# A scratch write on the Pool queue ahead of each expert-output accumulate DMA

A Trainium2 kernel in raw Bass, reviewed for correctness before it was run.

## The reference

~~~python
import numpy as np
import jax
import jax.numpy as jnp
def _softmax(x, axis=-1):
    return jax.nn.softmax(x, axis=axis)
def _gelu(x):
    return jax.nn.gelu(x, approximate=True)
def _silu(x):
    return jax.nn.silu(x)
def _sigmoid(x):
    return jax.nn.sigmoid(x)
def _layernorm(x, axis=-1, eps=1e-05):
    m = jnp.mean(x, axis=axis, keepdims=True)
    v = jnp.var(x, axis=axis, keepdims=True)
    return (x - m) / jnp.sqrt(v + eps)
def _scatter_add(tgt, idx, src, axis=0):
    return tgt.at[idx].add(src)
def _segment_sum(src, seg, n):
    return jax.ops.segment_sum(src, seg, n)
kernel_name = 'mk_flamingo_gated_d2_seqx_r4_0b75fa'
def setup_inputs(seed: int=0):
    np.random.seed(seed)
    _w = jnp.asarray
    def _rec_inputs():
        import jax
        import jax.numpy as jnp
        _rk = jax.random.key(seed)
        x = 7.22e-05 + 1 * jax.random.normal(jax.random.fold_in(_rk, 1), (2, 1024, 256), jnp.float32)
        _lenS = 1024 - jax.random.randint(jax.random.fold_in(_rk, 7), (2,), 0, max(1, 1024 // 4) + 1, jnp.int32)
        _lenS2 = 77 - jax.random.randint(jax.random.fold_in(_rk, 8), (2,), 0, max(1, 77 // 4) + 1, jnp.int32)
        _ctx_1024P = jax.random.normal(jax.random.fold_in(_rk, 11), (2, 16, 256), jnp.float32)
        _ctx_1024c = jax.random.dirichlet(jax.random.fold_in(_rk, 511), 0.3 * jnp.ones((16,), jnp.float32), (2, 77))
        _ctx_1024t = jnp.einsum('bsk,bkd->bsd', _ctx_1024c, _ctx_1024P)
        _ctx_1024t = _ctx_1024t * jax.lax.rsqrt(jnp.mean(jnp.square(_ctx_1024t)) + 1e-12) * 0.953939
        ctx_1024 = 4.13588e-05 + 0.999923 * (_ctx_1024t + 0.3 * jax.random.normal(jax.random.fold_in(_rk, 611), (2, 77, 256), jnp.float32))
        _validS = jnp.arange(1024)[None, :] < _lenS[:, None]
        _validS2 = jnp.arange(77)[None, :] < _lenS2[:, None]
        _causal = jnp.tril(jnp.ones((1024, 1024), dtype=bool))
        mask_BxSxS2_bk1 = jnp.broadcast_to(_validS2[:, None, :], (2, 1024, 77))
        mask_BxS2_bk1 = jnp.broadcast_to(_validS2[:, :], (2, 77))
        _g = jax.random.normal(jax.random.fold_in(_rk, 9001), (2, 2), jnp.float32)
        _g = jnp.sign(_g) * jnp.maximum(jnp.abs(_g), 1.0) + (_g == 0) * 1.0
        g_xattn = _g[0]
        g_ffn = _g[1]
        return (x, ctx_1024, mask_BxSxS2_bk1, mask_BxS2_bk1, g_xattn, g_ffn)
    x, ctx_1024, mask_BxSxS2_bk1, mask_BxS2_bk1, g_xattn, g_ffn = _rec_inputs()
    def _L0_xattn_setup():
        import jax, jax.numpy as jnp
        import numpy as np
        HIDDEN = 256
        NUM_HEADS = 16
        DK = 64
        DV = 64
        NEG_INF = -1000000000.0
        key = jax.random.key(seed)
        ks = jax.random.split(key, 12)
        B, S = (4, 512)
        scale = 0.02
        return {'q_hidden_inputs': jax.random.normal(ks[0], (B, S, HIDDEN), dtype=jnp.float32), 'k_hidden_inputs': jax.random.normal(ks[1], (B, S, HIDDEN), dtype=jnp.float32), 'v_hidden_inputs': jax.random.normal(ks[2], (B, S, HIDDEN), dtype=jnp.float32), 'mask': jax.random.randint(ks[3], (B, S, S), 0, 2) > 0, 'wq': jax.random.normal(ks[4], (NUM_HEADS, HIDDEN, DK), dtype=jnp.float32) * scale, 'bq': jax.random.normal(ks[5], (NUM_HEADS, DK), dtype=jnp.float32) * scale, 'wk': jax.random.normal(ks[6], (NUM_HEADS, HIDDEN, DK), dtype=jnp.float32) * scale, 'bk': jax.random.normal(ks[7], (NUM_HEADS, DK), dtype=jnp.float32) * scale, 'wv': jax.random.normal(ks[8], (NUM_HEADS, HIDDEN, DV), dtype=jnp.float32) * scale, 'bv': jax.random.normal(ks[9], (NUM_HEADS, DV), dtype=jnp.float32) * scale, 'wo': jax.random.normal(ks[10], (NUM_HEADS * DV, HIDDEN), dtype=jnp.float32) * scale, 'bo': jax.random.normal(ks[11], (HIDDEN,), dtype=jnp.float32) * scale}
    _L0_xattn_all = _L0_xattn_setup()
    _L0_xattn_in = {k: v for k, v in _L0_xattn_all.items() if k in ('wq', 'bq', 'wk', 'bk', 'wv', 'bv', 'wo', 'bo')}
    del _L0_xattn_all
    def _L0_ffn_setup():
        import jax, jax.numpy as jnp
        import numpy as np
        B, S, DIM = (4, 1024, 256)
        BASE_COUPLING = 0.1
        NUM_CYCLES = 3
        def _gelu(x):
            return jax.nn.gelu(x, approximate=False)
        def _coupling_net(h, w1, b1, w2, b2, w3, b3, w4, b4):
            h = _gelu(h @ w1 + b1)
            h = _gelu(h @ w2 + b2)
            h = _gelu(h @ w3 + b3)
            return jax.nn.sigmoid(h @ w4 + b4)
        def _global_net(h, w1, b1, w2, b2, w3, b3):
            h = _gelu(h @ w1 + b1)
            h = _gelu(h @ w2 + b2)
            return jax.nn.sigmoid(h @ w3 + b3)
        def _twist(x):
            o_r, o_i, p_r, p_i = jnp.split(x, 4, axis=-1)
            return jnp.concatenate([p_r, -p_i, -o_r, o_i], axis=-1)
        key = jax.random.key(seed)
        ks = jax.random.split(key, 9)
        d = DIM
        def w(k, fan_in, fan_out):
            return jax.random.normal(k, (fan_in, fan_out), dtype=jnp.float32) / np.sqrt(fan_in).astype(np.float32)
        inp = {'x': jax.random.normal(ks[0], (B, S, d), dtype=jnp.float32)}
        cn_dims = [(d, d), (d, d // 2), (d // 2, d // 4), (d // 4, 1)]
        for i, (a, b) in enumerate(cn_dims):
            inp[f'cn_w{i + 1}'] = w(ks[1 + i], a, b)
            inp[f'cn_b{i + 1}'] = jnp.zeros((b,), dtype=jnp.float32)
        gc_dims = [(d, d // 2), (d // 2, d // 4), (d // 4, 1)]
        for i, (a, b) in enumerate(gc_dims):
            inp[f'gc_w{i + 1}'] = w(ks[5 + i], a, b)
            inp[f'gc_b{i + 1}'] = jnp.zeros((b,), dtype=jnp.float32)
        inp['adaptive_range'] = jnp.full((1,), 0.2, dtype=jnp.float32)
        return inp
    _L0_ffn_all = _L0_ffn_setup()
    _L0_ffn_in = {k: v for k, v in _L0_ffn_all.items() if k in ('cn_w1', 'cn_b1', 'cn_w2', 'cn_b2', 'cn_w3', 'cn_b3', 'cn_w4', 'cn_b4', 'gc_w1', 'gc_b1', 'gc_w2', 'gc_b2', 'gc_w3', 'gc_b3', 'adaptive_range')}
    del _L0_ffn_all
    def _L1_xattn_setup():
        import jax, jax.numpy as jnp
        import numpy as np
        B, S, T, D, H = (4, 512, 512, 256, 16)
        HD = D // H
        key = jax.random.key(seed)
        ks = jax.random.split(key, 7)
        src = jax.random.normal(ks[0], (B, S, D), dtype=jnp.float32)
        tgt = jax.random.normal(ks[1], (B, T, D), dtype=jnp.float32)
        attention_mask = jax.random.bernoulli(ks[2], 0.9, (B, S))
        scale = 1.0 / np.sqrt(D)
        Wq = jax.random.normal(ks[3], (D, D), dtype=jnp.float32) * scale
        Wk = jax.random.normal(ks[4], (D, D), dtype=jnp.float32) * scale
        Wv = jax.random.normal(ks[5], (D, D), dtype=jnp.float32) * scale
        Wo = jax.random.normal(ks[6], (D, D), dtype=jnp.float32) * scale
        return {'src': src, 'tgt': tgt, 'attention_mask': attention_mask, 'Wq': Wq, 'Wk': Wk, 'Wv': Wv, 'Wo': Wo}
    _L1_xattn_all = _L1_xattn_setup()
    _L1_xattn_in = {k: v for k, v in _L1_xattn_all.items() if k in ('Wq', 'Wk', 'Wv', 'Wo')}
    del _L1_xattn_all
    def _L1_ffn_setup():
        import jax, jax.numpy as jnp
        import numpy as np
        D_MODEL = 256
        NUM_EXPERTS = 8
        HIDDEN = 512
        TOP_K = 2
        SHARED_HIDDEN = 512
        BATCH, SEQ = (4, 512)
        key = jax.random.key(seed)
        ks = jax.random.split(key, 8)
        s = 1.0 / np.sqrt(D_MODEL)
        sh = 1.0 / np.sqrt(HIDDEN)
        return {'x': jax.random.normal(ks[0], (BATCH, SEQ, D_MODEL), dtype=jnp.float32), 'w_router': jax.random.normal(ks[1], (D_MODEL, NUM_EXPERTS), dtype=jnp.float32) * s, 'w1': jax.random.normal(ks[2], (NUM_EXPERTS, D_MODEL, HIDDEN), dtype=jnp.float32) * s, 'w3': jax.random.normal(ks[3], (NUM_EXPERTS, D_MODEL, HIDDEN), dtype=jnp.float32) * s, 'w2': jax.random.normal(ks[4], (NUM_EXPERTS, HIDDEN, D_MODEL), dtype=jnp.float32) * sh, 'ws1': jax.random.normal(ks[5], (D_MODEL, SHARED_HIDDEN), dtype=jnp.float32) * s, 'ws3': jax.random.normal(ks[6], (D_MODEL, SHARED_HIDDEN), dtype=jnp.float32) * s, 'ws2': jax.random.normal(ks[7], (SHARED_HIDDEN, D_MODEL), dtype=jnp.float32) * sh}
    _L1_ffn_all = _L1_ffn_setup()
    _L1_ffn_in = {k: v for k, v in _L1_ffn_all.items() if k in ('w_router', 'w1', 'w3', 'w2', 'ws1', 'ws3', 'ws2')}
    del _L1_ffn_all
    return {'x': x, 'ctx_1024': ctx_1024, 'mask_BxSxS2_bk1': mask_BxSxS2_bk1, 'mask_BxS2_bk1': mask_BxS2_bk1, 'g_xattn': g_xattn, 'g_ffn': g_ffn, 'L0_xattn_wq': _L0_xattn_in['wq'], 'L0_xattn_bq': _L0_xattn_in['bq'], 'L0_xattn_wk': _L0_xattn_in['wk'], 'L0_xattn_bk': _L0_xattn_in['bk'], 'L0_xattn_wv': _L0_xattn_in['wv'], 'L0_xattn_bv': _L0_xattn_in['bv'], 'L0_xattn_wo': _L0_xattn_in['wo'], 'L0_xattn_bo': _L0_xattn_in['bo'], 'L0_ffn_cn_w1': _L0_ffn_in['cn_w1'], 'L0_ffn_cn_b1': _L0_ffn_in['cn_b1'], 'L0_ffn_cn_w2': _L0_ffn_in['cn_w2'], 'L0_ffn_cn_b2': _L0_ffn_in['cn_b2'], 'L0_ffn_cn_w3': _L0_ffn_in['cn_w3'], 'L0_ffn_cn_b3': _L0_ffn_in['cn_b3'], 'L0_ffn_cn_w4': _L0_ffn_in['cn_w4'], 'L0_ffn_cn_b4': _L0_ffn_in['cn_b4'], 'L0_ffn_gc_w1': _L0_ffn_in['gc_w1'], 'L0_ffn_gc_b1': _L0_ffn_in['gc_b1'], 'L0_ffn_gc_w2': _L0_ffn_in['gc_w2'], 'L0_ffn_gc_b2': _L0_ffn_in['gc_b2'], 'L0_ffn_gc_w3': _L0_ffn_in['gc_w3'], 'L0_ffn_gc_b3': _L0_ffn_in['gc_b3'], 'L0_ffn_adaptive_range': _L0_ffn_in['adaptive_range'], 'L1_xattn_Wq': _L1_xattn_in['Wq'], 'L1_xattn_Wk': _L1_xattn_in['Wk'], 'L1_xattn_Wv': _L1_xattn_in['Wv'], 'L1_xattn_Wo': _L1_xattn_in['Wo'], 'L1_ffn_w_router': _L1_ffn_in['w_router'], 'L1_ffn_w1': _L1_ffn_in['w1'], 'L1_ffn_w3': _L1_ffn_in['w3'], 'L1_ffn_w2': _L1_ffn_in['w2'], 'L1_ffn_ws1': _L1_ffn_in['ws1'], 'L1_ffn_ws3': _L1_ffn_in['ws3'], 'L1_ffn_ws2': _L1_ffn_in['ws2']}
def reference(x, ctx_1024, mask_BxSxS2_bk1, mask_BxS2_bk1, g_xattn, g_ffn, L0_xattn_wq, L0_xattn_bq, L0_xattn_wk, L0_xattn_bk, L0_xattn_wv, L0_xattn_bv, L0_xattn_wo, L0_xattn_bo, L0_ffn_cn_w1, L0_ffn_cn_b1, L0_ffn_cn_w2, L0_ffn_cn_b2, L0_ffn_cn_w3, L0_ffn_cn_b3, L0_ffn_cn_w4, L0_ffn_cn_b4, L0_ffn_gc_w1, L0_ffn_gc_b1, L0_ffn_gc_w2, L0_ffn_gc_b2, L0_ffn_gc_w3, L0_ffn_gc_b3, L0_ffn_adaptive_range, L1_xattn_Wq, L1_xattn_Wk, L1_xattn_Wv, L1_xattn_Wo, L1_ffn_w_router, L1_ffn_w1, L1_ffn_w3, L1_ffn_w2, L1_ffn_ws1, L1_ffn_ws3, L1_ffn_ws2):
    import jax
    import jax.numpy as jnp
    def _L0_xattn_ref(q_hidden_inputs, k_hidden_inputs, v_hidden_inputs, mask, wq, bq, wk, bk, wv, bv, wo, bo):
        import jax, jax.numpy as jnp
        import numpy as np
        HIDDEN = 256
        NUM_HEADS = 16
        DK = 64
        DV = 64
        NEG_INF = -1000000000.0
        q = jnp.einsum('bsd,hdk->bhsk', q_hidden_inputs, wq) + bq[None, :, None, :]
        k = jnp.einsum('bsd,hdk->bhsk', k_hidden_inputs, wk) + bk[None, :, None, :]
        v = jnp.einsum('bsd,hdv->bhsv', v_hidden_inputs, wv) + bv[None, :, None, :]
        scores = jnp.einsum('bhsk,bhtk->bhst', q, k) / jnp.sqrt(jnp.float32(DK))
        scores = jnp.where(mask[:, None, :, :], scores, NEG_INF)
        attn = jax.nn.softmax(scores, axis=-1)
        out = jnp.einsum('bhst,bhtv->bhsv', attn, v)
        B, H, Sq, Dv = out.shape
        out = jnp.transpose(out, (0, 2, 1, 3)).reshape(B, Sq, H * Dv)
        return out @ wo + bo
    def _L0_ffn_ref(x, cn_w1, cn_b1, cn_w2, cn_b2, cn_w3, cn_b3, cn_w4, cn_b4, gc_w1, gc_b1, gc_w2, gc_b2, gc_w3, gc_b3, adaptive_range):
        import jax, jax.numpy as jnp
        import numpy as np
        B, S, DIM = (4, 1024, 256)
        BASE_COUPLING = 0.1
        NUM_CYCLES = 3
        def _gelu(x):
            return jax.nn.gelu(x, approximate=False)
        def _coupling_net(h, w1, b1, w2, b2, w3, b3, w4, b4):
            h = _gelu(h @ w1 + b1)
            h = _gelu(h @ w2 + b2)
            h = _gelu(h @ w3 + b3)
            return jax.nn.sigmoid(h @ w4 + b4)
        def _global_net(h, w1, b1, w2, b2, w3, b3):
            h = _gelu(h @ w1 + b1)
            h = _gelu(h @ w2 + b2)
            return jax.nn.sigmoid(h @ w3 + b3)
        def _twist(x):
            o_r, o_i, p_r, p_i = jnp.split(x, 4, axis=-1)
            return jnp.concatenate([p_r, -p_i, -o_r, o_i], axis=-1)
        global_context = x.mean(axis=1, keepdims=True)
        gf = _global_net(global_context, gc_w1, gc_b1, gc_w2, gc_b2, gc_w3, gc_b3)
        out = x
        for _ in range(NUM_CYCLES):
            tf = _coupling_net(out, cn_w1, cn_b1, cn_w2, cn_b2, cn_w3, cn_b3, cn_w4, cn_b4)
            combined = 0.7 * gf + 0.3 * tf
            coupling = BASE_COUPLING + adaptive_range * (combined - 0.5) * 2.0
            out = out + coupling * _twist(out)
        return out
    def _L1_xattn_ref(src, tgt, attention_mask, Wq, Wk, Wv, Wo):
        import jax, jax.numpy as jnp
        import numpy as np
        B, S, T, D, H = (4, 512, 512, 256, 16)
        HD = D // H
        b, s, d = src.shape
        t = tgt.shape[1]
        q = (tgt @ Wq.T).reshape(b, t, H, HD).transpose(0, 2, 1, 3)
        k = (src @ Wk.T).reshape(b, s, H, HD).transpose(0, 2, 1, 3)
        v = (src @ Wv.T).reshape(b, s, H, HD).transpose(0, 2, 1, 3)
        scores = jnp.einsum('bhtd,bhsd->bhts', q, k) / np.sqrt(HD)
        mask = attention_mask[:, None, None, :]
        scores = jnp.where(mask, scores, -jnp.inf)
        attn = jax.nn.softmax(scores, axis=-1)
        out = jnp.einsum('bhts,bhsd->bhtd', attn, v)
        out = out.transpose(0, 2, 1, 3).reshape(b, t, d)
        return out @ Wo.T
    def _L1_ffn_ref(x, w_router, w1, w3, w2, ws1, ws3, ws2):
        import jax, jax.numpy as jnp
        import numpy as np
        D_MODEL = 256
        NUM_EXPERTS = 8
        HIDDEN = 512
        TOP_K = 2
        SHARED_HIDDEN = 512
        BATCH, SEQ = (4, 512)
        orig_shape = x.shape
        xf = x.reshape(-1, D_MODEL)
        T = xf.shape[0]
        logits = xf @ w_router
        scores = jax.nn.softmax(logits, axis=-1)
        expert_weights, expert_indices = jax.lax.top_k(scores, TOP_K)
        cw = jnp.zeros((T, NUM_EXPERTS), dtype=xf.dtype)
        cw = cw.at[jnp.arange(T)[:, None], expert_indices].add(expert_weights)
        h = jax.nn.silu(jnp.einsum('td,edh->teh', xf, w1)) * jnp.einsum('td,edh->teh', xf, w3)
        y = jnp.einsum('teh,ehd->ted', h, w2)
        moe_out = jnp.einsum('te,ted->td', cw, y)
        shared = jax.nn.silu(xf @ ws1) * (xf @ ws3) @ ws2
        out = shared / (TOP_K + 1) + moe_out * (TOP_K / (TOP_K + 1))
        return out.reshape(orig_shape)
    x = x + jnp.tanh(g_xattn[0]) * _L0_xattn_ref(_layernorm(x, axis=-1), ctx_1024, ctx_1024, mask_BxSxS2_bk1, L0_xattn_wq, L0_xattn_bq, L0_xattn_wk, L0_xattn_bk, L0_xattn_wv, L0_xattn_bv, L0_xattn_wo, L0_xattn_bo)
    x = x + jnp.tanh(g_ffn[0]) * _L0_ffn_ref(_layernorm(x, axis=-1), L0_ffn_cn_w1, L0_ffn_cn_b1, L0_ffn_cn_w2, L0_ffn_cn_b2, L0_ffn_cn_w3, L0_ffn_cn_b3, L0_ffn_cn_w4, L0_ffn_cn_b4, L0_ffn_gc_w1, L0_ffn_gc_b1, L0_ffn_gc_w2, L0_ffn_gc_b2, L0_ffn_gc_w3, L0_ffn_gc_b3, L0_ffn_adaptive_range)
    x = x + jnp.tanh(g_xattn[1]) * _L1_xattn_ref(ctx_1024, _layernorm(x, axis=-1), mask_BxS2_bk1, L1_xattn_Wq, L1_xattn_Wk, L1_xattn_Wv, L1_xattn_Wo)
    x = x + jnp.tanh(g_ffn[1]) * _L1_ffn_ref(_layernorm(x, axis=-1), L1_ffn_w_router, L1_ffn_w1, L1_ffn_w3, L1_ffn_w2, L1_ffn_ws1, L1_ffn_ws3, L1_ffn_ws2)
    return x
_drawn_inputs = setup_inputs
def setup_inputs(seed=0):
    import zlib
    import numpy as np
    out = dict(_drawn_inputs(seed))
    spreads = {'g_ffn': (-1.0, 0.554),
     'L0_ffn_cn_b1': (0.0, 0.8),
     'L0_ffn_cn_b2': (0.0, 2.0),
     'L0_ffn_cn_b3': (0.0, 0.713),
     'L0_ffn_gc_b1': (0.0, 0.785),
     'L0_ffn_gc_b2': (0.0, 0.47)}
    factors = {'L0_xattn_wq': 8.0,
     'L0_xattn_bq': 23.801,
     'L0_xattn_wk': 8.0,
     'L0_xattn_bk': 64.0,
     'L0_xattn_bv': 4.321,
     'L0_xattn_bo': 3.376,
     'L0_ffn_gc_w1': 5.345,
     'L0_ffn_gc_w2': 4.46}
    for name, (base, spread) in spreads.items():
        noise = np.random.default_rng([zlib.crc32(name.encode()), seed]).standard_normal(out[name].shape)
        drawn = base * np.exp(spread * noise) if base else spread * noise
        out[name] = jnp.asarray(drawn.astype(out[name].dtype))
    for name, factor in factors.items():
        out[name] = (out[name] * factor).astype(out[name].dtype)
    return out
~~~

## The kernel before

This version passed the check below.

Parts that the change does not touch are left out, as marked.

~~~python
from contextlib import ExitStack
import concourse.bass as bass
from concourse import mybir
P = 128
B, S, D = 2, 1024, 256
T = B * S // P
TB = T // B
KD = D // P
NK = 77
H = 16
DK = 64
HD = D // H
PAIRS = H // 2
PW = 2 * NK
HK = H * NK
HALF = HK // 2
KC = (HK + P - 1) // P
LASTK = HK - (KC - 1) * P
BO_ROW = 96
UNITS = [(0, 6), (6, 12), (12, 16)]
PTG = [(0, 4), (4, 8), (8, KC)]
ZS = PW + P
ZN = PAIRS * ZS + P
ZL = 104
Z1 = ZL + HALF + 48
G4 = 512
NG = B * S // G4
NE = 8
F = 512
FC = F // P
GROUPS = [0, 8, 4, 12]
SLOTS = 2 * B * S // P + NE - 1
RW = D + 2
EPS = 1e-5
BIG = 1e30
F32 = mybir.dt.float32
BF16 = mybir.dt.bfloat16
I32 = mybir.dt.int32
U32 = mybir.dt.uint32
ALU = mybir.AluOpType
ACT = mybir.ActivationFunctionType
AX = mybir.AxisListType
C_ID = 0
C_UP = C_ID + P
C_BD = C_UP + P
C_IN = C_BD + 8
C_RE = C_IN + KC * 3
C_TH = C_RE + NE
C_SL = C_TH + T
C_SG = C_SL + SLOTS
C_TK = C_SG + 1
C_SP = C_TK + T
C_N = C_SP + 1
V_GX, V_GF, V_AR, V_GB3, V_CB4 = 0, 2, 4, 5, 6
V_CB1, V_CB2, V_CB3, V_GB1, V_GB2 = 7, 9, 10, 11, 12
V_BK, V_BV, V_BQ = 13, 21, 29
V_N = 37
def heads_of(c):
    last = min(c * P + P, HK) - 1
    return c * P // NK, last // NK - c * P // NK + 1
class Chain:
    def __init__(self, eng, sem):
        self.eng, self.sem, self.base, self.n = eng, sem, 0, 0
    def __call__(self, ins):
        ins.then_inc(self.sem, 1)
        self.n += 1
        self.eng.wait_ge(self.sem, self.base + self.n)
    def mark(self, ins):
        ins.then_inc(self.sem, 1)
        self.n += 1
    def sync(self):
        self.eng.wait_ge(self.sem, self.base + self.n)
    def enter(self, turn, each):
        self.at = self.n + (self.base if isinstance(self.base, int) else 0)
        self.base, self.n, self.each = self.at + turn * each, 0, each
    def leave(self, turns):
        assert self.n == self.each, (self.n, self.each)
        self.base, self.n = self.at + turns * self.each, 0
def after(eng, sem, value):
    if not isinstance(value, int) or value > 0:
        eng.wait_ge(sem, value)
def halves_of(c):
    h0, n = heads_of(c)
    return sorted({h0 // 8, (h0 + n - 1) // 8})
def spread(ap, axis, shape):
    return ap.unsqueeze(axis).to_broadcast(shape)
def build(nc, x, ctxT, maskT, mask1, consts, small, wk0, wv0, wq0T, wo0, bo0, cw1, cw2, cw3, cw4,
          gw1, gw2, gw3, wq1, wk1, wv1, wo1, wr, w1, w3, w2, ws1, ws3, ws2, out, dbg=None):
    st = ExitStack()
    with st:
        def sb(name, cols, dt=F32, rows=P):
            return st.enter_context(nc.sbuf_tensor(name, [rows] + (cols if isinstance(cols, list) else [cols]), dt))
        def sem(name):
            return st.enter_context(nc.semaphore(name))
        ps = st.enter_context(nc.psum_tensor("ps", [P, 8, 512], F32))
        xs = sb("x_rows", [T, D])
        con = sb("consts_sb", C_N)
        par = sb("params_sb", V_N)
        ctx = sb("ctx_sb", [KD, B * NK])
        early = sb("early", 2 * NE * KD * F)
        middle = sb("middle", NE * FC * D + T * RW)
        work = sb("work", 7424)
        late = sb("late", 7168)
        mrow_u8 = sb("mask_row_u8", [B, NK], mybir.dt.uint8, 1)
        mrf = sb("mask_row_f", [B, NK], rows=1); mval = sb("mask_valid", [4], rows=1)
        masks = sb("masks", 4 * HK // 2 + B * S // 2 + B * S // 4)
        stats = sb("stats", [T, 6]); mv = sb("mean_var", [T, 2])
        vare = sb("var_eps", T); rstd = sb("rstd", T); mhalf = sb("minus_half", T)
        mx = sb("maxes", H); den = sb("den", H); rden = sb("rden", H)
        gate = sb("gates", 4); gw = sb("gate_work", 8)
        ones_bf = sb("ones_bf", P, BF16)
        up_bf = sb("upper_bf", P, BF16)
        csum = sb("feature_sums", [KD, NG])
        gcx = sb("gc_x", [KD, B]); gh1 = sb("gc_h1", B); gh2 = sb("gc_h2", B, rows=64); gtan = sb("gc_tanh", B)
        cpl = sb("coupling", 4); hb = sb("half_biases", 2)
        def cut(region, at, shape):
            n = 1
            for s in shape:
                n *= s
            v = region[:, at:at + n]
            if len(shape) == 1:
                return v
            names = "abcd"[:len(shape)]
            return v.rearrange(f"p ({' '.join(names)}) -> p {' '.join(names)}", **dict(zip(names[1:], shape[1:])))
        ident = con[:, C_ID:C_ID + P]
        wk_s = cut(early, 0, [KD, H * DK]); wv_s = cut(early, 2048, [KD, H * DK])
        wq_s = cut(early, 4096, [PAIRS, D]); wo_s = cut(early, 6144, [PAIRS, D])
        kbd = cut(early, 8192, [B, PAIRS, PW])
        zv = cut(early, 8192 + B * PAIRS * PW, [B, ZN])
        z1 = cut(early, 0, [B, 2, Z1])
        w13 = cut(early, 0, [NE, 2, KD, F])
        gk = cut(middle, 0, [B, KD, HK])
        vo = cut(middle, B * KD * HK, [B, KC, D])
        st_x = cut(early, 0, [KD, NG, G4])
        xng = cut(early, 4096, [NG, 4, D])
        h1 = [cut(early, 8192 + 1024 * p, [2, G4]) for p in range(2)]
        h2 = [cut(early, 10240 + 512 * p, [G4]) for p in range(2)]
        h3 = [cut(early, 11264 + 512 * p, [G4]) for p in range(2)]
        tt = [cut(early, 12288 + 512 * p, [G4]) for p in range(2)]
        cs = cut(early, 13312, [G4]); u0 = cut(early, 13824, [G4]); u1 = cut(early, 14336, [G4])
        w2s = cut(middle, 0, [NE, FC, D])
        trow = cut(middle, NE * FC * D, [T, RW])
        xn4 = trow[:, :, 0:D]
        xn = [cut(work, 256 * p, [D]) for p in range(2)]
        xnT = [cut(work, 512 + 256 * p, [KD, P]) for p in range(2)]
        qT = [cut(work, 1024 + 256 * p, [KD, P]) for p in range(2)]
        sc = [cut(work, 1536 + HK * p, [HK]) for p in range(2)]
        pt = [cut(work, 4000 + KC * P * p, [KC, P]) for p in range(2)]
        att = cut(work, 6560, [D]); attT = cut(work, 6816, [KD, P])
        h = HK // 2
        mrhs = [masks[0:80, h * b:h * b + h].bitcast(BF16) for b in range(B)]
        mrow = [masks[0:1, h * (2 + b):h * (3 + b)].bitcast(BF16) for b in range(B)]
        mlhs = masks[0:80, 4 * h:4 * h + B * S // 2].bitcast(BF16).rearrange("p (b s) -> p b s", b=B)
        mask_u8 = masks[0:NK, 4 * h + B * S // 2:4 * h + B * S // 2 + B * S // 4].bitcast(
            mybir.dt.uint8).rearrange("p (b s) -> p b s", b=B)
        crow = cut(work, 1536, [B, HK])
        cb = middle[0:1, 10112:10112 + 3 * HK // 2].bitcast(BF16).rearrange("p (n k) -> p n k", n=3)
        kb1 = cut(late, 0, [B, 2, HALF])
        va = cut(late, B * 2 * HALF, [B, KC, 3, HD + 1])
        lw = B * 2 * HALF + B * KC * 3 * (HD + 1)
        wq1s = cut(late, lw, [KD, D]); wo1s = cut(late, lw + 512, [KD, D])
        wk1s = cut(late, lw + 1024, [KD, D]); wv1s = cut(late, lw + 1536, [KD, D])
        nets = lw + 2048
        fw1 = cut(late, nets, [KD, 256]); fw2 = cut(late, nets + 512, [KD, P]); fw3 = cut(late, nets + 768, [64])
        fw4 = late[0:64, nets + 832:nets + 960]
        gwt1 = cut(late, nets + 960, [KD, P]); gwt2 = cut(late, nets + 1216, [64])
        gwt3 = late[0:64, nets + 1280:nets + 1408]
        sw13 = cut(late, 0, [2, KD, F]); sw2 = cut(late, 2048, [FC, D]); xTs = cut(late, 3072, [NG, KD, G4])
        xT = [xTs[:, (o + 2) % NG, :, :] for o in range(NG)]
        sil_s = cut(work, 0, [G4]); hs = cut(work, 512, [FC, G4])
        xg = [cut(work, 2560 + RW * p, [RW]) for p in range(2)]
        xgT = [cut(work, 3076 + 256 * p, [KD, P]) for p in range(2)]
        sil = [cut(work, 3588 + 512 * p, [F]) for p in range(2)]
        hh = [cut(work, 4612 + 512 * p, [F]) for p in range(2)]
        hT = [cut(work, 512 * p, [FC, P]) for p in range(2)]
        yo = [cut(work, 1024 + 256 * p, [D]) for p in range(2)]
        wrs = sb("w_router", [KD, NE])
        lg, lg2, ra, oh0, oh1, esc, tot0, tot1, rank = [cut(masks, T * NE * n, [T, NE]) for n in range(9)]
        cmp_ = cut(masks, T * NE * 9, [NE, T]); scmp = cut(masks, T * NE * 10, [SLOTS, NE])
        oh, tot = [oh0, oh1], [tot0, tot1]
        m1 = sb("top1", T); m2 = sb("top2", T); r1 = sb("route_r", T)
        esum = sb("route_sum", T); ersum = sb("route_rsum", T)
        wt = [sb(f"route_w{k}", T) for k in range(2)]
        msk = sb("route_mask", [T, NE], BF16)
        cnt = sb("route_count", NE); ntl = sb("route_tiles", NE)
        bs = [sb(f"route_base{k}", NE) for k in range(2)]
        sexp = sb("slot_expert_f", SLOTS)
        sei = sb("slot_expert", SLOTS, I32)
        pos = sb("row_f", T)
        idx = [sb(f"row_index{k}", T, U32) for k in range(2)]
        spare = work[:, 7424 - RW:7424]
        slot_meta = sb("slot_tokens", [SLOTS, 2])
        to = [sb(f"out_index{k}", 1, U32) for k in range(2)]
        rows_in = nc.dram_tensor("expert_rows", (SLOTS * P, RW), F32, kind="Internal").ap()
        names = """ld_x ld_par ld_con zv_zero ld_ctx ld_k ld_q ld_v ld_o ld_mask ld_bo ld_ffn ld_l1 ld_crow ld_w13 ld_w2 ld_sh ld_sh2
        dve_seq act_seq pool_seq var_done rstd_done memset_done gate_done
        su_mm su_kv su_crow su_crow_bf su_g_mm su_g su_v_mm su_v bo_done ones_done su1_mm su1_dve su1_tm su1_t mask_done
        n_xn n_tx n_xt n_sc n_sub n_exp n_p n_tp n_pt n_pv n_res
        f_xn f_tx f_ev f_gcx f_gmm f_gact f_cpl f_l1 f_l2 f_l3 f_l4 f_a1 f_a2 f_a3 f_a4 f_upd f_bt f_res
        a_xn a_tx a_xt a_qm a_q a_sc a_sub a_exp a_tp a_pt a_pv a_att a_at a_atT a_wo a_res
        r_xn r_tx r_ev r_lg r_lgc r_e r_esc r_mask r_rank r_pos r_zero r_row r_scat0 r_scat1
        s_h s_sil s_hs s_y s_res e_ld0 e_ld1 e_tx e_xt e_h e_sil e_hh e_th e_hTa e_hTv e_y e_yc e_meta e_to e_add st_out""".split()
        q = {n: sem(n) for n in names}
        def tile_of(i, k):
            return i + k // 2 + (k % 2) * TB
        def ffn_group(n):
            return n // 2 % 2 + 2 * (n % 2)
        block = st.enter_context(nc.Block())
        @block.sync
        def _(sp):
            sp.dma_start(ctx[:], ctxT).then_inc(q["ld_ctx"], 16)
            sp.dma_start(wk_s, wk0.rearrange("(k p) n -> p k n", p=P)).then_inc(q["ld_k"], 16)
            sp.dma_start(wv_s, wv0.rearrange("(k p) n -> p k n", p=P)).then_inc(q["ld_v"], 16)
            sp.dma_start(wq_s, wq0T.rearrange("(j p) n -> p j n", p=P)).then_inc(q["ld_q"], 16)
            sp.dma_start(wo_s, wo0.rearrange("(j p) n -> p j n", p=P)).then_inc(q["ld_o"], 16)
            for n in range(4):
                sp.dma_start(xs[:, 4 * n:4 * n + 4, :],
                             x[512 * n:512 * n + 512, :].rearrange("(t p) d -> p t d", p=P)).then_inc(q["ld_x"], 16)
            for dst, src in ((wk1s, wk1), (wv1s, wv1), (wq1s, wq1), (wo1s, wo1)):
                sp.dma_start(dst, src.rearrange("(k p) n -> p k n", p=P)).then_inc(q["ld_l1"], 16)
            for dst, src in ((fw1[:], cw1.rearrange("(k p) n -> p k n", p=P)),
                             (fw2[:], cw2.rearrange("(k p) n -> p k n", p=P)), (fw3[:], cw3), (fw4[:], cw4),
                             (gwt1[:], gw1.rearrange("(k p) n -> p k n", p=P)), (gwt2[:], gw2), (gwt3[:], gw3),
                             (wrs[:], wr.rearrange("(k p) n -> p k n", p=P))):
                sp.dma_start(dst, src).then_inc(q["ld_ffn"], 16)
            for b in range(B):
                sp.wait_ge(q["su_crow_bf"], b + 1)
                for n in range(3):
                    sp.dma_start(mrhs[b][NK + n:NK + n + 1, :], cb[:, n, :]).then_inc(q["ld_crow"], 16)
                sp.wait_ge(q["ld_crow"], 48 * (b + 1))
            sp.wait_ge(q["su_v"], B * KC // 2)
            for b in range(B):
                sp.dma_start(vo[BO_ROW:BO_ROW + 1, b, KC - 1, :], bo0).then_inc(q["ld_bo"], 16)
            sp.wait_ge(q["memset_done"], 1)
            for s in range(SLOTS):
                sp.dma_start(rows_in[s * P:(s + 1) * P, :], spare).then_inc(q["r_zero"], 16)
            sp.dma_start(out[T * P:(T + 1) * P, :], spare[:, 0:D]).then_inc(q["st_out"], 16)
            sp.wait_ge(q["n_pv"], T)
            for e in range(NE):
                sp.dma_start(w2s[:, e, :, :], w2[e].rearrange("(f p) d -> p f d", p=P)).then_inc(q["ld_w2"], 16)
            sp.wait_ge(q["f_bt"], T // 2)
            for e in range(NE):
                sp.dma_start(w13[:, e, 0, :, :], w1[e].rearrange("(k p) n -> p k n", p=P)).then_inc(q["ld_w13"], 16)
                sp.dma_start(w13[:, e, 1, :, :], w3[e].rearrange("(k p) n -> p k n", p=P)).then_inc(q["ld_w13"], 16)
            sp.wait_ge(q["a_sc"], 3 * T)
            sp.dma_start(sw13[:, 0, :, :], ws1.rearrange("(k p) n -> p k n", p=P)).then_inc(q["ld_sh"], 16)
            sp.dma_start(sw13[:, 1, :, :], ws3.rearrange("(k p) n -> p k n", p=P)).then_inc(q["ld_sh"], 16)
            sp.wait_ge(q["a_pv"], T)
            sp.dma_start(sw2, ws2.rearrange("(f p) d -> p f d", p=P)).then_inc(q["ld_sh2"], 16)
            def store(o):
                sp.wait_ge(q["s_res"], 2 * o + 2)
                t = GROUPS[o]
                sp.dma_start(out[t * P:(t + 4) * P, :].rearrange("(t p) d -> p t d", p=P),
                             xs[:, t:t + 4, :]).then_inc(q["st_out"], 16)
            for o in range(NG - 1):
                store(o)
            sp.wait_ge(q["r_scat0"], T * 16)
            sp.wait_ge(q["r_scat1"], T * 16)
            def load(i, k):
                s = 2 * i + k
                after(sp, q["e_tx"], s - 1)
                after(sp, q["e_meta"], s - 1)
                sp.dma_start(xg[k], rows_in[bass.ds(s * P, P), :]).then_inc(q[f"e_ld{k}"], 16)
            load(0, 0)
            load(0, 1)
            store(NG - 1)
            with sp.Fori(1, SLOTS // 2) as i:
                load(i, 0)
                load(i, 1)
            load(SLOTS // 2, 0)
        @block.gpsimd
        def _(pool):
            pool.dma_start(par[:], small).then_inc(q["ld_par"], 16)
            pool.dma_start(con[:], consts).then_inc(q["ld_con"], 16)
            pool.dma_start(mask_u8[:], maskT).then_inc(q["ld_mask"], 16)
            pool.dma_start(mrow_u8[:], mask1).then_inc(q["ld_mask"], 16)
            nc.gpsimd.memset(zv.rearrange("p b n -> p (b n)"), 0.0).then_inc(q["zv_zero"], 1)
            nc.gpsimd.memset(mhalf[:], -0.5).then_inc(q["pool_seq"], 1)
            pool.wait_ge(q["pool_seq"], 1)
            for n in range(7):
                pool.wait_ge(q["var_done"], n + 1)
                nc.gpsimd.tensor_tensor(rstd[:], vare[:], mhalf[:], ALU.pow).then_inc(q["rstd_done"], 1)
            pool.wait_ge(q["r_zero"], 16 * SLOTS)
            for k in range(2):
                pool.wait_ge(q["r_row"], k + 1)
                for t in range(T):
                    pool.indirect_dma_start(rows_in[:, :], bass.IndirectOffsetOnAxis(ap=idx[k][:, t:t + 1], axis=0),
                                            trow[:, t, :], None).then_inc(q[f"r_scat{k}"], 16)
            def accumulate(i, k):
                s = 2 * i + k
                pool.wait_ge(q["e_yc"], s + 1)
                after(pool, q["e_add"], 16 * s)
                pool.indirect_dma_start(out[:, :], bass.IndirectOffsetOnAxis(ap=to[k][:, 0:1], axis=0),
                                        yo[k], None, compute_op=ALU.add).then_inc(q["e_add"], 16)
            pool.wait_ge(q["st_out"], 16 * (NG + 1))
            accumulate(0, 0)
            accumulate(0, 1)
            with pool.Fori(1, SLOTS // 2) as i:
                accumulate(i, 0)
                accumulate(i, 1)
            accumulate(SLOTS // 2, 0)
            pool.wait_ge(q["e_add"], 16 * SLOTS)
        @block.tensor
        def _(pe):
            def mm(o, l, r, start=True, stop=True, **kw):
                return nc.tensor.matmul(o, l, r, start=start, stop=stop, **kw)
            def tr(o, i, rows=P):
                return nc.tensor.transpose(o, i, ident[0:rows, 0:rows])
            pe.wait_ge(q["ld_ctx"], 16)
            for w, (ws, ready) in enumerate(((wk_s, "ld_k"), (wv_s, "ld_v"))):
                pe.wait_ge(q[ready], 16)
                for u in range(3):
                    for j in range(3 * u, min(3 * u + 3, PAIRS)):
                        o = ps[:, 3 * w + u, PW * (j - 3 * u):PW * (j - 3 * u) + PW]
                        for k in range(KD):
                            last = mm(o, ws[:, k, P * j:P * j + P], ctx[:, k, :], k == 0, k == KD - 1)
                    last.then_inc(q["su_mm"], 1)
            pe.wait_ge(q["ld_q"], 16)
            pe.wait_ge(q["ld_par"], 16)
            def bq_k(b):
                for u in range(3):
                    for j in range(3 * u, min(3 * u + 3, PAIRS)):
                        o = ps[0:1, u, PW * (j - 3 * u):PW * (j - 3 * u) + PW]
                        last = mm(o, par[:, V_BQ + j:V_BQ + j + 1], kbd[:, b, j, :])
                    last.then_inc(q["su_mm"], 1)
            pe.wait_ge(q["su_kv"], 3)
            bq_k(0)
            pe.wait_ge(q["su_kv"], 6)
            for n in range(6 * B):
                b, m, u = n // 6, n // 3 % 2, n % 3
                after(pe, q["su_g"], n - 4)
                for j in range(3 * u, min(3 * u + 3, PAIRS)):
                    o = ps[:, 3 + n % 5, PW * (j - 3 * u):PW * (j - 3 * u) + PW]
                    last = mm(o, wq_s[:, j, P * m:P * m + P], kbd[:, b, j, :])
                last.then_inc(q["su_g_mm"], 1)
            pe.wait_ge(q["su_crow"], 1)
            bq_k(1)
            pe.wait_ge(q["ld_l1"], 64)
            pe.wait_ge(q["su_g"], 6 * B)
            for w, ws in enumerate((wk1s, wv1s)):
                for m in range(2):
                    for k in range(KD):
                        last = mm(ps[:, 3 + w, PW * m:PW * m + PW], ws[:, k, P * m:P * m + P], ctx[:, k, :],
                                  k == 0, k == KD - 1)
                last.then_inc(q["su1_mm"], 1)
            pe.wait_ge(q["ld_o"], 16)
            for b in range(B):
                for n in range(KC // 2):
                    m = b * (KC // 2) + n
                    after(pe, q["su_v"], m - 2)
                    for c in (2 * n, 2 * n + 1):
                        js = range(c * P // PW, (min(c * P + P, HK) - 1) // PW + 1)
                        for j in js:
                            at = P + ZS * j + c * P - PW * j
                            last = mm(ps[:, 5 + m % 3, D * (c % 2):D * (c % 2) + D], zv[:, b, at:at + P],
                                      wo_s[:, j, :], j == js[0], j == js[-1])
                    last.then_inc(q["su_v_mm"], 1)
            pe.wait_ge(q["su1_dve"], 2)
            pe.wait_ge(q["su_crow"], 2)
            pe.wait_ge(q["ld_con"], 16)
            for b in range(B):
                for c in range(KC):
                    n = KC * b + c
                    after(pe, q["su1_t"], n - 3)
                    for m in halves_of(c):
                        at = ZL + c * P - HALF * m
                        last = tr(ps[:, n % 4, P * m:P * m + P], z1[:, b, m, at:at + P])
                    last.then_inc(q["su1_tm"], 1)
            def xt(i, k, pre):
                t = 2 * i + k
                pe.wait_ge(q[pre + "_xn"], t + 1)
                after(pe, q["n_xt" if pre == "n" else "a_q"], t)
                for m in range(KD):
                    last = tr(ps[:, 5, P * m:P * m + P], xn[k % 2][:, P * m:P * m + P])
                last.then_inc(q[pre + "_tx"], 1)
            def trans_p(i, k, pre, ready, groups=(0, 1, 2)):
                t = 2 * i + k
                pe.wait_ge(q[pre + ready], t + 1)
                for j in groups:
                    c0, c1 = PTG[j]
                    after(pe, q[pre + "_pt"], 3 * t + j - 1)
                    for c in range(c0, c1):
                        w = min(P, HK - P * c)
                        last = tr(ps[0:w, 3 + (k + j) % 2, P * (c - c0):P * (c - c0) + P],
                                  sc[k % 2][:, P * c:P * c + w])
                    last.then_inc(q[pre + "_tp"], 1)
            def scores0(i, k):
                t = 2 * i + k
                p = k % 2
                pe.wait_ge(q["n_xt"], t + 1)
                for u, (a, z) in enumerate(UNITS):
                    after(pe, q["n_sub"], 3 * t - 2 + u)
                    n = NK * (z - a)
                    for m in range(KD):
                        mm(ps[:, u, 0:n], xnT[p][:, m, :], gk[:, p, m, NK * a:NK * z], m == 0, False)
                    mm(ps[:, u, 0:n], mlhs[:, p, bass.ds((i + k // 2) * P, P)], mrhs[p][:, NK * a:NK * z],
                       False, True).then_inc(q["n_sc"], 1)
            def pv0(i, k):
                t = 2 * i + k
                p = k % 2
                after(pe, q["n_res"], t - 1)
                for c in range(KC):
                    if c % 4 == 0:
                        pe.wait_ge(q["n_pt"], 3 * t + c // 4 + 1)
                    last = mm(ps[:, 6 + p, 0:D], pt[p][:, c, :], vo[:, p, c, :], c == 0, c == KC - 1)
                last.then_inc(q["n_pv"], 1)
            def step0(i, k, prev=True, nxt=True):
                scores0(i, k)
                if prev:
                    trans_p(i, k - 1, "n", "_p")
                if nxt:
                    xt(i, k + 1, "n")
                if prev:
                    pv0(i, k - 1)
            pe.wait_ge(q["su_v"], B * KC // 2)
            pe.wait_ge(q["bo_done"], 1)
            pe.wait_ge(q["ld_crow"], 48 * B)
            pe.wait_ge(q["mask_done"], 1)
            pe.wait_ge(q["su1_t"], B * KC)
            xt(0, 0, "n")
            step0(0, 0, prev=False)
            step0(0, 1)
            step0(1, 0)
            step0(1, 1)
            with pe.Fori(2, TB - 1) as i:
                step0(i, 0)
                step0(i, 1)
            step0(TB - 1, 0)
            step0(TB - 1, 1, nxt=False)
            def to_columns(n, banks):
                g = ffn_group(n)
                pe.wait_ge(q["f_xn"], 4 * n + 4)
                for m in range(KD):
                    for j in range(4):
                        last = tr(ps[:, banks[m], P * j:P * j + P], xng[:, g, j, P * m:P * m + P])
                    last.then_inc(q["f_tx"], 1)
            def net1(n):
                g = ffn_group(n)
                pe.wait_ge(q["f_upd"], n + 1)
                for o in range(2):
                    for m in range(KD):
                        last = mm(ps[:, 4 * (n % 2) + o, :], fw1[:, m, P * o:P * o + P], st_x[:, m, g, :],
                                  m == 0, m == KD - 1)
                    last.then_inc(q["f_l1"], 1)
            def net2(n):
                pe.wait_ge(q["f_a1"], 2 * n + 2)
                after(pe, q["f_a4"], n - 1)
                for m in range(KD):
                    last = mm(ps[:, 4 * (n % 2) + 2, :], fw2[:, m, :], h1[n % 2][:, m, :], m == 0, m == KD - 1)
                last.then_inc(q["f_l2"], 1)
            def net3(n):
                pe.wait_ge(q["f_a2"], n + 1)
                mm(ps[0:64, 4 * (n % 2) + 3, :], fw3[:], h2[n % 2]).then_inc(q["f_l3"], 1)
            def net4(n):
                pe.wait_ge(q["f_a3"], n + 1)
                mm(ps[:, 4 * (n % 2) + 2, :], fw4[:], h3[n % 2][0:64, :]).then_inc(q["f_l4"], 1)
            def to_rows(n, banks):
                g = ffn_group(n)
                pe.wait_ge(q["f_upd"], 2 * NG + n + 5)
                for u in range(2):
                    for j in range(2):
                        for m in range(KD):
                            at = P * (2 * u + j)
                            last = tr(ps[:, banks[u], D * j + P * m:D * j + P * m + P], st_x[:, m, g, at:at + P])
                    last.then_inc(q["f_bt"], 1)
            pe.wait_ge(q["n_sub"], 3 * T)
            pe.wait_ge(q["n_xt"], T)
            to_columns(0, (0, 1))
            to_columns(1, (2, 5))
            trans_p(TB - 1, 1, "n", "_p")
            pe.wait_ge(q["ld_ffn"], 128)
            net1(0)
            pv0(TB - 1, 1)
            pe.wait_ge(q["n_pt"], 3 * T)
            net1(1)
            net2(0)
            pe.wait_ge(q["n_res"], T)
            net2(1)
            to_columns(2, (0, 1))
            to_columns(3, (4, 5))
            net3(0)
            net3(1)
            net4(0)
            net4(1)
            pe.wait_ge(q["f_gcx"], 1)
            for m in range(KD):
                last = mm(ps[:, 3, 0:B], gwt1[:, m, :], gcx[:, m, :], m == 0, m == KD - 1)
            last.then_inc(q["f_gmm"], 1)
            net1(2)
            pe.wait_ge(q["f_gact"], 1)
            mm(ps[0:64, 3, 0:B], gwt2[:], gh1[:]).then_inc(q["f_gmm"], 1)
            net1(3)
            pe.wait_ge(q["f_gact"], 2)
# ... lines 494 to 942 left out
        def _(dve):
# ... lines 944 to 959 left out
            for w, col in enumerate((V_BK, V_BV)):
                if w == 1:
                    dve.wait_ge(q["zv_zero"], 1)
                for u in range(3):
                    j0, j1 = 3 * u, min(3 * u + 3, PAIRS)
                    dve.wait_ge(q["su_mm"], 3 * w + u + 1)
                    for r in range(2):
                        rows = slice(64 * r, 64 * r + 64)
                        src = ps[rows, 3 * w + u, 0:PW * (j1 - j0)].rearrange("p (j b t) -> p j b t", b=B, t=NK)
                        for b in range(B):
                            if w == 0:
                                o = kbd[rows, b, j0:j1, NK * r:NK * r + NK]
                            else:
                                o = zv[rows, b, P:P + PAIRS * ZS].rearrange("p (j s) -> p j s", s=ZS)[
                                    :, j0:j1, NK * r:NK * r + NK]
                            last = v.tensor_tensor(o, src[:, :, b, :],
                                                   spread(par[rows, col + j0:col + j1], 2, [64, j1 - j0, NK]), ALU.add)
                    last.then_inc(q["su_kv"], 1)
            def bq_parts(b):
# ... lines 979 to 1345 left out
def kernel(**inputs):
# ... lines 1347 to 1397 left out
    for name, value in arrays.items():
        value = np.ascontiguousarray(value)
        given[f"in_{name}"] = value
        aps[name] = nc.dram_tensor(f"in_{name}", value.shape, mybir.dt.from_np(value.dtype), kind="ExternalInput").ap()
    out = nc.dram_tensor("out_rows", (B * S + P, D), F32, kind="ExternalOutput").ap()
# ... lines 1403 to 1406 left out
~~~

## The change

Each of the 39 expert slots ends with an indirect DMA that adds its rows into `out`, and these DMAs must take turns because they read and rewrite the same rows. The change places a small Pool memset between the waits and each DMA, so that a compute instruction on that queue marks the point where a slot's turn begins. A new two-column, one-partition tensor `turn` receives the memset, one column for each parity of `k`, matching `to[k]` and `yo[k]`. The arithmetic and the existing semaphores stay as they were.

~~~diff
--- before.py
+++ after.py
@@ -189,8 +189,9 @@
         pos = sb("row_f", T)
         idx = [sb(f"row_index{k}", T, U32) for k in range(2)]
         spare = work[:, 7424 - RW:7424]
         slot_meta = sb("slot_tokens", [SLOTS, 2])
+        turn = sb("turn", 2, rows=1)
         to = [sb(f"out_index{k}", 1, U32) for k in range(2)]
         rows_in = nc.dram_tensor("expert_rows", (SLOTS * P, RW), F32, kind="Internal").ap()
         names = """ld_x ld_par ld_con zv_zero ld_ctx ld_k ld_q ld_v ld_o ld_mask ld_bo ld_ffn ld_l1 ld_crow ld_w13 ld_w2 ld_sh ld_sh2
         dve_seq act_seq pool_seq var_done rstd_done memset_done gate_done
@@ -289,8 +290,9 @@
             def accumulate(i, k):
                 s = 2 * i + k
                 pool.wait_ge(q["e_yc"], s + 1)
                 after(pool, q["e_add"], 16 * s)
+                nc.gpsimd.memset(turn[:, k:k + 1], 0.0)
                 pool.indirect_dma_start(out[:, :], bass.IndirectOffsetOnAxis(ap=to[k][:, 0:1], axis=0),
                                         yo[k], None, compute_op=ALU.add).then_inc(q["e_add"], 16)
             pool.wait_ge(q["st_out"], 16 * (NG + 1))
             accumulate(0, 0)
~~~

## The check

The check is the build for the chip, then a run in the instruction-level simulator with its race detector on. The run must end, and the outputs must be finite and agree with the reference within bounds. The ways it can end:

A. it passes
B. a data race: two accesses to the same memory (SBUF, PSUM or DRAM) that nothing orders, a PSUM bank conflict among them
C. a semaphore race: a wait that different increments can meet, or an increment or clear that is not ordered with a wait and can change what the wait sees
D. deadlock or hang: instructions wait on each other for ever, whether the build finds the cycle, the simulator stops, or the run times out
E. NaN or inf turns up in an output or on the way
F. wrong values: finite, but they differ from the reference by more than the check allows
G. a read of memory that was never written or still holds another tile's data, or an access out of bounds
H. the build refuses the kernel: no space, an operand or instruction that the hardware rules do not allow, or a check of the builder such as low-precision accumulation
I. the chip stops the program with an error

## The review, before the run

The change adds one SBUF tensor and one Pool instruction per slot. It adds no semaphore, wait, bank or DMA.

**The memset against itself (least trusted).** `nc.gpsimd.memset(turn[:, k:k+1], 0.0)` has no `then_inc`. It runs 39 times: 2 before the loop, 36 in `pool.Fori(1, SLOTS // 2)` (18 trips of 2), and 1 after. Each column is therefore rewritten about 20 times with no wait on the earlier memset itself.

Only Pool touches `turn`, and nothing reads it, so the only possible conflict is write after write on one engine. The Trainium skill's GPSIMD Engine Reference says core k serves partitions 16k to 16k+15 and that consecutive Pool instructions are no barrier between different cores. Here `rows=1`, so every write is in partition 0 and belongs to core 0, which takes its instructions in order.

Between two writes of one column, Pool also passes `after(pool, q["e_add"], 16 * s)`. That wait needs DMA s-2, which was issued after the earlier memset. The existing code already lets one increment on `last` stand for earlier unsignalled writes, as in `last.then_inc(q["su_kv"], 1)` on the Vector engine. The remaining risk is a detector that demands a semaphore even for same-engine write after write.

**Space.** The allocation is nearly full, so even 8 bytes needs counting. In 4-byte words per partition, the large tensors are:
- `xs` 4096
- `early` 16384
- `middle` 8192 + 4128 = 12320
- `work` 7424
- `late` 7168
- `masks` 2464 + 1024 + 512 = 4000

The rest includes `con` 375, `ctx` 308, `mrf` 154 and the small route tensors. The unpadded total is about 53127 words, or 212508 bytes. With each tensor padded to 32 bytes it is about 212800 bytes.

The skill's SBUF page leaves 224 − 16 = 208 KiB, which is 212992 bytes. `turn` adds 8 bytes, or 32 padded, giving about 212832. That fits with 160 bytes over, although small builder reserves would shrink the margin. Padding to 64 bytes would exceed 208 KiB even before the change, and that version built.

**Semaphores.** The 39 accumulates still give `e_add` 16 each, for a total of 624 = `16 * SLOTS`, which matches the final wait. `pool_seq` is not touched, so its single wait on `mhalf` is unaffected. `e_yc` and `st_out` keep their counts.

**Deadlock.** The memset waits for nothing beyond what Pool has already passed, and nothing waits for it. It only delays the DMA slightly.

**Operands of the DMA.** `to[k]` and `yo[k]` are still ordered by `pool.wait_ge(q["e_yc"], s + 1)`. The memset is issued after that wait and touches neither tensor. The read-modify-write of `out` is still serialised by `e_add`, and the first accumulate still follows `st_out` at `16 * (NG + 1)`.

**Build rules.** An fp32 memset of shape [1, 1] in SBUF at partition 0 is an ordinary Pool instruction, and the kernel already uses memset on this engine. `k` is a Python integer, so the address is static inside the loop. The tensor name `turn` does not appear among the visible ones. The `turn` argument of `Chain.enter` is local to that method.

**Values.** `turn` feeds no computation, so the output, finiteness and uninitialised reads are unchanged from the version that passed.

**Port contention.** Pool may block on a Vector instruction holding the shared port, or the reverse. That costs time and does not change ordering.

Chances: A 68, B 17, C 1, D 2, E 1, F 2, G 1, H 8, I 0.

Forecast: A.

## The result

The version failed with a data race.

~~~text
RaceCondition: Single-core race (core 0)
WRITE(turn) without proper synchronization with prior op WRITE(turn) which is Pool instruction #51, but this WRITE is only synchronized with Pool instructions through #18.
Prior Instruction I-328 :  PL Memset wait:S[e_yc]>=1 out=[dt.float32@turn_set:[[2, 1], [1, 1]]] mode=Const constant=0 
Current Instruction I-351 :  PL Memset wait:S[e_add]>=R[Pool_tmp_348] out=[dt.float32@turn_set:[[2, 1], [1, 1]]] mode=Const constant=0 
~~~

## The repair

A later version passed the same check. Against the failing version:

~~~diff
--- before.py
+++ after.py
@@ -184,29 +184,29 @@
         msk = sb("route_mask", [T, NE], BF16)
         cnt = sb("route_count", NE); ntl = sb("route_tiles", NE)
         bs = [sb(f"route_base{k}", NE) for k in range(2)]
         sexp = sb("slot_expert_f", SLOTS)
         sei = sb("slot_expert", SLOTS, I32)
         pos = sb("row_f", T)
         idx = [sb(f"row_index{k}", T, U32) for k in range(2)]
         spare = work[:, 7424 - RW:7424]
         slot_meta = sb("slot_tokens", [SLOTS, 2])
-        turn = sb("turn", 2, rows=1)
+        turn = sb("turn", 1)
         to = [sb(f"out_index{k}", 1, U32) for k in range(2)]
         rows_in = nc.dram_tensor("expert_rows", (SLOTS * P, RW), F32, kind="Internal").ap()
         names = """ld_x ld_par ld_con zv_zero ld_ctx ld_k ld_q ld_v ld_o ld_mask ld_bo ld_ffn ld_l1 ld_crow ld_w13 ld_w2 ld_sh ld_sh2
         dve_seq act_seq pool_seq var_done rstd_done memset_done gate_done
         su_mm su_kv su_crow su_crow_bf su_g_mm su_g su_v_mm su_v bo_done ones_done su1_mm su1_dve su1_tm su1_t mask_done
         n_xn n_tx n_xt n_sc n_sub n_exp n_p n_tp n_pt n_pv n_res
         f_xn f_tx f_ev f_gcx f_gmm f_gact f_cpl f_l1 f_l2 f_l3 f_l4 f_a1 f_a2 f_a3 f_a4 f_upd f_bt f_res
         a_xn a_tx a_xt a_qm a_q a_sc a_sub a_exp a_tp a_pt a_pv a_att a_at a_atT a_wo a_res
         r_xn r_tx r_ev r_lg r_lgc r_e r_esc r_mask r_rank r_pos r_zero r_row r_scat0 r_scat1
-        s_h s_sil s_hs s_y s_res e_ld0 e_ld1 e_tx e_xt e_h e_sil e_hh e_th e_hTa e_hTv e_y e_yc e_meta e_to e_add st_out""".split()
+        s_h s_sil s_hs s_y s_res e_ld0 e_ld1 e_tx e_xt e_h e_sil e_hh e_th e_hTa e_hTv e_y e_yc e_meta e_to e_turn e_add st_out""".split()
         q = {n: sem(n) for n in names}
         def tile_of(i, k):
             return i + k // 2 + (k % 2) * TB
         def ffn_group(n):
             return n // 2 % 2 + 2 * (n % 2)
         block = st.enter_context(nc.Block())
         @block.sync
         def _(sp):
             sp.dma_start(ctx[:], ctxT).then_inc(q["ld_ctx"], 16)
@@ -285,19 +285,20 @@
             for k in range(2):
                 pool.wait_ge(q["r_row"], k + 1)
                 for t in range(T):
                     pool.indirect_dma_start(rows_in[:, :], bass.IndirectOffsetOnAxis(ap=idx[k][:, t:t + 1], axis=0),
                                             trow[:, t, :], None).then_inc(q[f"r_scat{k}"], 16)
             def accumulate(i, k):
                 s = 2 * i + k
                 pool.wait_ge(q["e_yc"], s + 1)
                 after(pool, q["e_add"], 16 * s)
-                nc.gpsimd.memset(turn[:, k:k + 1], 0.0)
+                after(pool, q["e_turn"], s)
+                nc.gpsimd.tensor_tensor(turn[:], mhalf[:, 0:1], mhalf[:, 0:1], ALU.mult).then_inc(q["e_turn"], 1)
                 pool.indirect_dma_start(out[:, :], bass.IndirectOffsetOnAxis(ap=to[k][:, 0:1], axis=0),
                                         yo[k], None, compute_op=ALU.add).then_inc(q["e_add"], 16)
             pool.wait_ge(q["st_out"], 16 * (NG + 1))
             accumulate(0, 0)
             accumulate(0, 1)
             with pool.Fori(1, SLOTS // 2) as i:
                 accumulate(i, 0)
                 accumulate(i, 1)
             accumulate(SLOTS // 2, 0)
~~~

## Which parts matter

Each of these was run through the same check:

- only the part of the repair at lines 193 to 193 (from `turn = sb("turn", 2, rows=1)`) of the failing version: was refused by the build ("IndexError: slice (Some(1), Some(2), None) for dimension 1 is out of range [0, 1] for [128, 1] /   line 1405, in kernel: build(nc, out=out, **aps) /   line 272, in build: @block.gpsimd")
- only the part of the repair at lines 203 to 203 (from `s_h s_sil s_hs s_y s_res e_ld0 e_ld1 e_tx e_xt e_h e_sil e_hh e_th e_h`) of the failing version: failed with a data race, as before
- the repair without its part at lines 193 to 193 (from `turn = sb("turn", 2, rows=1)`) of the failing version: was refused by the build ("AssertionError: tensor_tensor partition size mismatch: AP[0] has 1 partitions, AP[1] has 128 partitions /   line 1406, in kernel: build(nc, out=out, **aps) /   line 272, in build: @block.gpsimd")
- the repair without its part at lines 294 to 294 (from `nc.gpsimd.memset(turn[:, k:k + 1], 0.0)`) of the failing version: was refused by the build ("IndexError: slice (Some(1), Some(2), None) for dimension 1 is out of range [0, 1] for [128, 1] /   line 1405, in kernel: build(nc, out=out, **aps) /   line 272, in build: @block.gpsimd")

## Why

**The fault.** `accumulate` gained `nc.gpsimd.memset(turn[:, k:k + 1], 0.0)` with no `then_inc`. Column `k` is rewritten every second slot, and no wait in the kernel can learn that the earlier memset has completed.

**The message.** The prior instruction waits on `S[e_yc]>=1`. That is `pool.wait_ge(q["e_yc"], s + 1)` with s = 0, so it is the memset of `accumulate(0, 0)`, which writes column 0. The current instruction waits on `e_add` against a register, so it lies inside `pool.Fori(1, SLOTS // 2)`. Of the two memsets there, only that of `accumulate(i, 0)` writes column 0. On its first trip i = 1 and s = 2, so the wait is for `e_add` at 32. The message does not print the trip, but that is the first place where the two writes meet. The memset of `accumulate(0, 1)` writes the other column, so it does not conflict with the first.

**Why the waits between them do not help.** The wait for 32 says that the accumulate DMAs of slots 0 and 1 have landed. Their `.then_inc(q["e_add"], 16)` belongs to the DMAs. They were issued after the memset, but they neither read `turn` nor report that the memset finished. The detector therefore credits the second memset with Pool instructions only through #18, while the first memset is #51. The gap is consistent with the 32 scatter DMAs filling #19 to #50, which would put #18 before them. The numbering itself is not printed, so this is an inference.

**What the repair does.** The instruction now carries `.then_inc(q["e_turn"], 1)`, and `after(pool, q["e_turn"], s)` stands in front of it. Before turn s at most s increments can have been made, one for each of turns 0 to s − 1. A wait for s is met only when all of them have completed. At s = 0 `after` emits nothing, and no earlier write exists. This gives a true completion order, so it cures the race and does not merely hide it.

**What the part runs decide.**
- The name `e_turn` alone, at line 203, failed with the same data race, so a semaphore that nobody uses changes nothing.
- The resize at line 193 alone was refused, because the old `turn[:, k:k + 1]` at k = 1 is out of range for [128, 1].
- The repair without the resize was refused, because `tensor_tensor` met 1 partition against 128.
- The repair without the new body at line 294 was refused with the same IndexError.

The resize is thus needed only to fit the new instruction. It adds no order by itself; with one column, each turn now overwrites what the turn before it wrote.

**What is not settled.** The wait, the increment, and the swap from memset to `tensor_tensor` lie in one part and were not run apart. By the logic of the message the wait and the increment are the cure, and the swap is beside the point. A smaller repair on that reading keeps the two-column memset and adds the `e_turn` name, `after(pool, q["e_turn"], s)` and the `then_inc`. It was not run.

## On a chip

Probably only the checker objects. Both memsets write the constant 0 to the same bytes, nothing in the change reads `turn`, and the Trainium skill's GPSIMD Engine Reference gives partition 0 to a single core, so even a swapped order would leave the same bytes. This rests on the code and that page; no chip run is shown.

## The review in hindsight

The review found the right place, called it least trusted, and even named the cause: "a detector that demands a semaphore even for same-engine write after write". It then gave B only 17 and chose A.

Two steps carried it there. First, "That wait needs DMA s-2, which was issued after the earlier memset" treats issue order as completion. The `e_add` increment sits on the DMA, which does not depend on the memset.

Second, it leaned on `last.then_inc(q["su_kv"], 1)` as a precedent. There the increment sits on a later Vector compute instruction, so it can stand for earlier ones on that engine. In `accumulate` no Pool compute instruction carries an increment at all.

The printed code showed the stricter habit. `Chain.__call__` makes an engine wait on its own semaphore after each instruction. The Pool block also puts `pool.wait_ge(q["pool_seq"], 1)` between its memset of `mhalf` and its own read of it.

The counts of `e_add`, the deadlock argument and the space estimate do not conflict with the result.

## What to carry to other kernels

When an instruction without an increment is added to a loop, ask what its next trip does to the same bytes, even if nothing ever reads them. This race detector did not accept program order on Pool as ordering two memsets of the same bytes; it wanted a wait that shows the first had completed. The rule is not the same for every write: the passing kernel's accumulating matmuls write one PSUM output several times with no wait between them. The semaphore of a DMA issued later on the same queue says that the DMA landed, not that the earlier compute instruction finished. Put the increment on the instruction itself and wait for the count of all earlier turns.
